# A change to a kernel

A Trainium2 kernel in Tile for eight cores. Each change is traced through the code before it is run; then its result is given, and at the end why.

## The inputs

From the reference program:

~~~python
kernel_name = 'mk_xattn_ffn_d1_seqx_r8_ecbbb5'
~~~

The reference program's inputs, by name, type and shape, before any split over the cores:

~~~text
x: bfloat16 [64, 128, 128]
ctx_768: bfloat16 [64, 77, 96]
L0_xattn_Wq: bfloat16 [128, 1024]
L0_xattn_Wk: bfloat16 [96, 1024]
L0_xattn_Wv: bfloat16 [96, 1024]
L0_xattn_Wo: bfloat16 [1024, 128]
L0_xattn_bo: bfloat16 [128]
L0_ffn_w_gate: bfloat16 [512, 128]
L0_ffn_w_up: bfloat16 [512, 128]
L0_ffn_w_down: bfloat16 [128, 512]
~~~

## The kernel

This version passes the check below.

~~~python
import concourse.bass as bass
import concourse.replica_groups as rg
from concourse import mybir
from concourse.masks import make_identity
BF = mybir.dt.bfloat16
F16 = mybir.dt.float16
F32 = mybir.dt.float32
ALU = mybir.AluOpType
ACTF = mybir.ActivationFunctionType
AX = mybir.AxisListType
ET = mybir.EngineType
ALL = ("core_a", "core_b", "hbm")
G = 4
NK = 77
RND = 1536.0
def input_shard_spec():
    return {"x": (ALL, None, None), "ctx_768": (ALL, None, None)}
def peer(arm, logical):
    node = arm.node_id_4
    dst = rg.logical_to_physical_core_id(logical % 128, node)
    a = rg.CoreAddress.from_physical(dst)
    return a.pnc, a.rid, rg.get_dma_mask_from_physical(arm.pa.phys, dst)
def arrivals(arm):
    base, node = arm.logical - arm.logical % 8, arm.node_id_4
    me = rg.logical_to_physical_core_id(base % 128, node)
    return sum(
        rg.get_dma_mask_from_physical(rg.logical_to_physical_core_id((base + r) % 128, node), me).bit_count()
        for r in range(1, 8)
    )
def kernel(tc, ins, outs):
    nc = tc.nc
    out = outs[0]
    V, A, P, T, S = nc.vector, nc.scalar, nc.gpsimd, nc.tensor, nc.sync
    from contextlib import ExitStack
    with ExitStack() as es:
        cst = es.enter_context(tc.sbuf_pool(name="cst", bufs=1))
        wk = es.enter_context(tc.sbuf_pool(name="wk", bufs=3))
        ps = es.enter_context(tc.psum_pool(name="ps", bufs=2))
        recv = [cst.tile([128, 7, 256], BF, name=f"recv{g}") for g in range(G)]
        x_sb = cst.tile([128, G, 2, 128], BF, name="x_sb")
        ctx_sb = cst.tile([128, 5, 96], BF, name="ctx_sb")
        wq_sb = cst.tile([128, 1024], BF, name="wq_sb")
        wk_sb = cst.tile([96, 1024], BF, name="wk_sb")
        wv_sb = cst.tile([96, 1024], BF, name="wv_sb")
        wo_sb = cst.tile([128, 8, 128], BF, name="wo_sb")
        bo_sb = cst.tile([128, 128], BF, name="bo_sb")
        wf_sb = cst.tile([128, 3, 512], BF, name="wf_sb")
        x_v = ins["x"].rearrange("(g b) t d -> g (b t) d", g=G).rearrange("g (p j) d -> p g j d", j=2)
        c_v = ins["ctx_768"].rearrange("b k c -> (b k) c")
        S.dma_start(out=x_sb[:, 0:1], in_=x_v[:, 0:1])
        A.dma_start(out=ctx_sb[:, 0:4], in_=c_v[0:512].rearrange("(c p) d -> p c d", p=128))
        A.dma_start(out=ctx_sb[0:104, 4], in_=c_v[512:616])
        S.dma_start(out=wk_sb[:], in_=ins["L0_xattn_Wk"][:, :])
        S.dma_start(out=wq_sb[:], in_=ins["L0_xattn_Wq"][:, :])
        A.dma_start(out=wv_sb[:], in_=ins["L0_xattn_Wv"][:, :])
        S.dma_start(out=x_sb[:, 1:G], in_=x_v[:, 1:G])
        S.dma_start(out=wo_sb[:], in_=ins["L0_xattn_Wo"].rearrange("(c p) o -> p c o", p=128))
        P.memset(bo_sb[:], 0.0)
        S.dma_start(out=bo_sb[0:1, :], in_=ins["L0_xattn_bo"].rearrange("(o d) -> o d", o=1))
        S.dma_start(out=wf_sb[:, 0], in_=ins["L0_ffn_w_gate"].rearrange("(p c) d -> p (c d)", c=4))
        S.dma_start(out=wf_sb[:, 1], in_=ins["L0_ffn_w_up"].rearrange("(p c) d -> p (c d)", c=4))
        S.dma_start(out=wf_sb[:, 2], in_=ins["L0_ffn_w_down"][:, :])
        idb = cst.tile([128, 128], BF, name="idb")
        make_identity(nc, idb[:])
        idh = cst.tile([128, 128], F16, name="idh")
        one0 = cst.tile([128, 128], BF, name="one0")
        V.memset(one0[:], 1.0)
        onef = cst.tile([128, 128], F32, name="onef")
        P.memset(onef[:], 1.0)
        mhalf = cst.tile([128, G, 2], F32, name="mhalf")
        V.memset(mhalf[:], -0.5)
        wake = cst.tile([128, 1], F32, name="wake")
        A.activation(wake[:], one0[:, 0:1], ACTF.Exp)
        xnT = cst.tile([128, G, 256], BF, name="xnT")
        ctxT = cst.tile([96, 616], BF, name="ctxT")
        QT = cst.tile([128, G, 8, 256], BF, name="QT")
        KT = cst.tile([128, G, 8, 154], BF, name="KT")
        VV = cst.tile([NK, 8, 16, 66], BF, name="VV")
        P.memset(VV[:, :, :, 64:65], 1.0)
        P.tensor_copy(idh[:], idb[:])
        den = cst.tile([128, 8, 2, 2, 4], F32, name="den")
        x1 = cst.tile([128, G, 2, 128], F32, name="x1")
        wgu = cst.tile([128, 2, 512], BF, name="wgu")
        wd = cst.tile([128, 4, 128], BF, name="wd")
        xo = cst.tile([128, G, 256], BF, name="xo")
        ot = cst.tile([128, G, 8, 2, 2, 64], BF, name="ot")
        mv1 = cst.tile([128, G, 2, 2], F32, name="mv1")
        rs1 = cst.tile([128, G, 2], F32, name="rs1")
        nb1 = cst.tile([128, G, 2], F32, name="nb1")
        def evac(eng, dst, src):
            if eng is A:
                A.copy(dst, src)
            else:
                V.tensor_copy(dst, src)
        def stats(dst, src, nm):
            st = wk.tile([128, 2, 6], F32, name=f"st_{nm}", tag="st")
            for j in range(2):
                V.bn_stats(st[:, j], src[:, j])
                V.bn_aggr(dst[:, j], st[:, j])
        def ln1_rows(gs):
            for g in range(gs.start, gs.stop):
                stats(mv1[:, g], x_sb[:, g], f"a{g}")
            V.tensor_scalar(rs1[:, gs], mv1[:, gs, :, 1], 1e-5, None, ALU.add)
            P.tensor_tensor(rs1[:, gs], rs1[:, gs], mhalf[:, gs], ALU.pow)
            V.scalar_tensor_tensor(nb1[:, gs], mv1[:, gs, :, 0], -1.0, rs1[:, gs], ALU.mult, ALU.mult)
        def ln1_apply(g, eng):
            xn = wk.tile([128, 2, 128], BF, name=f"xn{g}", tag="xn")
            for j in range(2):
                eng.tensor_scalar(xn[:, j], x_sb[:, g, j], rs1[:, g, j:j + 1], nb1[:, g, j:j + 1], ALU.mult, ALU.add)
            pt = ps.tile([128, 2, 128], BF, name=f"xt{g}", tag="sm")
            for j in range(2):
                T.transpose(pt[:, j], xn[:, j], idb[:])
            V.tensor_copy(xnT[:, g], pt[:].rearrange("p j t -> p (j t)"))
        def ctx_t():
            pt = ps.tile([96, 616], BF, name="ctxT_ps", tag="sm")
            for c in range(5):
                n = 128 if c < 4 else 104
                T.transpose(pt[:, c * 128:c * 128 + n], ctx_sb[0:n, c], idb[0:n, 0:n])
            V.tensor_copy(ctxT[:], pt[:])
        def qt(g, c, eng):
            pq = ps.tile([128, 2, 256], F32, name=f"q{g}{c}", tag="sm")
            for i in range(2):
                T.matmul(pq[:, i], wq_sb[:, bass.ts(2 * c + i, 128)], xnT[:, g], start=True, stop=True)
            evac(eng, QT[:, g, 2 * c:2 * c + 2], pq[:])
        def kt(g, c, eng):
            n = 3 if c < 2 else 2
            pk = ps.tile([128, 3, 154], F32, name=f"k{g}{c}", tag="sm")
            for i in range(n):
                T.matmul(pk[:, i], wk_sb[:, bass.ts(3 * c + i, 128)], ctxT[:, g * 154:(g + 1) * 154], start=True, stop=True)
            evac(eng, KT[:, g, 3 * c:3 * c + n], pk[:, 0:n])
        def vv(b, i, eng):
            pv = ps.tile([NK, 512], F32, name=f"v{b}{i}", tag="sm")
            T.matmul(pv[:], ctxT[:, b * NK:(b + 1) * NK], wv_sb[:, bass.ts(i, 512)], start=True, stop=True)
            evac(eng, VV[:, b, 8 * i:8 * i + 8, 0:64], pv[:].rearrange("k (h d) -> k h d", d=64))
        pts, ons, pTs = {}, {}, {}
        def scores(n):
            b, c = divmod(n, 2)
            g, hb = divmod(b, 2)
            sp = [ps.tile([NK, 4, 128], F32, name=f"s{n}{s}", tag="s", bufs=3) for s in range(2)]
            for i in range(4):
                for s in range(2):
                    pr = 4 * c + i
                    rows = slice(64 * s, 64 * s + 64)
                    T.matmul(
                        sp[s][:, i].rearrange("k (j p) -> k j p", j=2),
                        KT[rows, g, pr, hb * NK:(hb + 1) * NK],
                        QT[rows, g, pr].rearrange("d (j h p) -> d j h p", j=2, h=2)[:, :, hb],
                        start=True, stop=True,
                    )
            pt = wk.tile([NK, 2, 4, 128], BF, name=f"p{n}", tag="pt")
            for s in range(2):
                A.activation(pt[:, s], sp[s][:], ACTF.Exp, scale=0.125)
            pts[n] = pt
        def heads_out(n):
            b, c = divmod(n, 2)
            pt = pts.pop(n)
            o = ps.tile([128, 2, 512], F32, name=f"o{n}", tag="o", bufs=1)
            for i in range(4):
                for s in range(2):
                    T.matmul(o[:, s, bass.ts(i, 65)], pt[:, s, i], VV[:, b, 2 * (4 * c + i) + s, 0:65], start=True, stop=True)
            ov = o[:, :, 0:260].rearrange("p s (i e) -> p s i e", e=65)
            V.reciprocal(den[:, b, c], ov[:, :, :, 64])
            on = wk.tile([128, 4, 2, 64], BF, name=f"on{n}", tag="on")
            V.tensor_tensor(
                on[:].rearrange("p i s d -> p s i d"), ov[:, :, :, 0:64],
                den[:, b, c].unsqueeze(3).to_broadcast([128, 2, 4, 64]), ALU.mult,
            )
            ons[n] = on
        def heads_t(n):
            b, c = divmod(n, 2)
            g, hb = divmod(b, 2)
            on = ons.pop(n)
            if c == 0:
                pTs[b] = ps.tile([128, 8, 2, 64], BF, name=f"oT{b}", tag="pT", bufs=1)
            pT = pTs[b]
            for i in range(4):
                T.transpose(pT[:, 4 * c + i].rearrange("p j t -> p (j t)"), on[:, i].rearrange("p s d -> p (s d)"), idb[:])
            if c == 1:
                V.tensor_copy(ot[:, g, :, :, hb], pT[:])
                pTs.pop(b)
        def wo(g):
            y = ps.tile([128, 2, 128], F32, name=f"y{g}", tag="sm")
            for j in range(2):
                for pr in range(8):
                    T.matmul(y[:, j], ot[:, g, pr, j].rearrange("p h t -> p (h t)"), wo_sb[:, pr], start=pr == 0, stop=False)
                T.matmul(y[:, j], one0[:], bo_sb[:], start=False, stop=True)
            V.tensor_tensor(x1[:, g], y[:], x_sb[:, g], ALU.add)
        asum = cst.tile([128, 3], F32, name="asum")
        wm = cst.tile([128, 3], F32, name="wm")
        wr = cst.tile([128, 3], F32, name="wr")
        t1s = []
        def ternary_a():
            V.tensor_reduce(asum[:], wf_sb[:], AX.X, ALU.add, apply_absolute_value=True)
            msum = ps.tile([128, 3], F32, name="msum", tag="sm")
            T.matmul(msum[:], onef[:], asum[:], start=True, stop=True)
            V.tensor_scalar(wm[:], msum[:], 1.0 / 65536, 1e-5, ALU.mult, ALU.max)
            V.reciprocal(wr[:], wm[:])
            for w in range(3):
                t0 = wk.tile([128, 512], F32, name=f"t0{w}", tag="t0")
                P.tensor_scalar(t0[:], wf_sb[:, w], wr[:, w:w + 1], 1.0, ALU.mult, ALU.min)
                t1 = wk.tile([128, 512], F16, name=f"t1{w}", tag="t1")
                P.tensor_scalar(t1[:], t0[:], -1.0, RND, ALU.max, ALU.add)
                t1s.append(t1)
        def ternary_b(w):
            t1 = t1s[w]
            pw = ps.tile([128, 4, 128], F16, name=f"pw{w}", tag="sm")
            for c in range(4):
                src = t1[:, bass.ts(c, 128)] if w < 2 else t1[:].rearrange("o (p c) -> o c p", c=4)[:, c]
                T.transpose(pw[:, c], src, idh[:])
            dst = wgu[:, w] if w < 2 else wd[:].rearrange("p c o -> p (c o)")
            V.tensor_scalar(dst, pw[:].rearrange("p c o -> p (c o)"), -RND, None, ALU.add)
        cs, fs, dqs, hqs, dhs = {}, {}, {}, {}, {}
        def ffn_a(g):
            mv = wk.tile([128, 2, 2], F32, name=f"mvf{g}", tag="mv")
            stats(mv, x1[:, g], f"f{g}")
            rs = wk.tile([128, 2], F32, name=f"rsf{g}", tag="rs")
            V.tensor_scalar(rs[:], mv[:, :, 1], 1e-5, None, ALU.add)
            c = wk.tile([128, 2, 128], F32, name=f"c{g}", tag="c", bufs=4)
            for j in range(2):
                P.tensor_scalar(c[:, j], x1[:, g, j], -1.0, mv[:, j, 0:1], ALU.mult, ALU.add)
            P.tensor_tensor(rs[:], rs[:], mhalf[:, g], ALU.pow)
            cs[g], fs[g] = c, rs
        def ffn_b(g):
            c, rs = cs[g], fs[g]
            am = wk.tile([128, 2], F32, name=f"am{g}", tag="am")
            V.tensor_reduce(am[:], c[:], AX.X, ALU.max, apply_absolute_value=True)
            an = wk.tile([128, 2], F32, name=f"an{g}", tag="an", bufs=4)
            V.tensor_tensor(an[:], am[:], rs[:], ALU.mult)
            V.tensor_scalar(an[:], an[:], 1e-5, None, ALU.max)
            ri = wk.tile([128, 2], F32, name=f"ri{g}", tag="ri")
            V.reciprocal(ri[:], an[:])
            f = wk.tile([128, 2], F32, name=f"f{g}", tag="f", bufs=4)
            V.scalar_tensor_tensor(f[:], ri[:], -127.0, rs[:], ALU.mult, ALU.mult)
            dq = wk.tile([128, 2, 2], F32, name=f"dq{g}", tag="dq", bufs=4)
            for w in range(2):
                P.tensor_scalar(dq[:, w], an[:], wm[:, w:w + 1], 1.0 / 127, ALU.mult, ALU.mult)
            fs[g], dqs[g] = f, dq
        qs, qTs, pus, sgs, hTs = {}, {}, {}, {}, {}
        def quant_x(t):
            g, j = divmod(t, 2)
            q = wk.tile([128, 128], F16, name=f"q{t}", tag="q")
            P.tensor_scalar(q[:], cs[g][:, j], fs[g][:, j:j + 1], RND, ALU.mult, ALU.add)
            qs[t] = q
        def codes_t(t):
            pq = ps.tile([128, 128], F16, name=f"pq{t}", tag="sm")
            T.transpose(pq[:], qs.pop(t)[:], idh[:])
            qT = wk.tile([128, 128], BF, name=f"qT{t}", tag="qT")
            A.activation(qT[:], pq[:], ACTF.Copy, bias=-RND)
            qTs[t] = qT
        def gate_up(t):
            g, j = divmod(t, 2)
            qT = qTs.pop(t)
            pg = ps.tile([128, 512], F32, name=f"pg{t}", tag="s", bufs=3)
            T.matmul(pg[:], qT[:], wgu[:, 0], start=True, stop=True)
            pu = ps.tile([128, 512], F32, name=f"pu{t}", tag="s", bufs=3)
            T.matmul(pu[:], qT[:], wgu[:, 1], start=True, stop=True)
            sg = wk.tile([128, 512], F32, name=f"sg{t}", tag="sg")
            A.activation(sg[:], pg[:], ACTF.Silu, scale=dqs[g][:, 0, j:j + 1])
            pus[t], sgs[t] = pu, sg
        def hidden(t):
            g, j = divmod(t, 2)
            dq = dqs[g]
            h = wk.tile([128, 512], F32, name=f"h{t}", tag="h")
            V.tensor_tensor(h[:], sgs.pop(t)[:], pus.pop(t)[:], ALU.mult)
            ah = wk.tile([128, 1], F32, name=f"ah{t}", tag="ah")
            V.tensor_reduce(ah[:], h[:], AX.X, ALU.max, apply_absolute_value=True)
            th = wk.tile([128, 1], F32, name=f"th{t}", tag="th")
            V.tensor_scalar(th[:], ah[:], dq[:, 1, j:j + 1], 1e-5, ALU.mult, ALU.max)
            rh = wk.tile([128, 1], F32, name=f"rh{t}", tag="rh")
            V.reciprocal(rh[:], th[:])
            fh = wk.tile([128, 1], F32, name=f"fh{t}", tag="fh")
            V.tensor_scalar(fh[:], rh[:], dq[:, 1, j:j + 1], 127.0, ALU.mult, ALU.mult)
            hq = wk.tile([128, 512], F16, name=f"hq{t}", tag="hq")
            P.tensor_scalar(hq[:], h[:], fh[:], RND, ALU.mult, ALU.add)
            dh = wk.tile([128, 1], F32, name=f"dh{t}", tag="dh")
            P.tensor_scalar(dh[:], th[:], wm[:, 2:3], 1.0 / 127, ALU.mult, ALU.mult)
            hqs[t], dhs[t] = hq, dh
        def hidden_t(t):
            hq = hqs.pop(t)
            ph = ps.tile([128, 4, 128], F16, name=f"ph{t}", tag="pT", bufs=1)
            for k in range(4):
                T.transpose(ph[:, k], hq[:, bass.ts(k, 128)], idh[:])
            hT = wk.tile([128, 4, 128], BF, name=f"hT{t}", tag="hTs")
            A.activation(hT[:], ph[:], ACTF.Copy, bias=-RND)
            hTs[t] = hT
        def down(t):
            g, j = divmod(t, 2)
            hT = hTs.pop(t)
            py = ps.tile([128, 128], F32, name=f"py{t}", tag="o", bufs=1)
            for k in range(4):
                T.matmul(py[:], hT[:, k], wd[:, k], start=k == 0, stop=k == 3)
            V.scalar_tensor_tensor(xo[:, g, bass.ts(j, 128)], py[:], dhs.pop(t)[:], x1[:, g, j], ALU.mult, ALU.add)
        warm = ps.tile([128, 8, 128], BF, name="warm", tag="sm")
        for i in range(24):
            T.transpose(warm[:, i % 8], idb[:], idb[:])
        es.enter_context(tc.manual_schedule(engines={ET.PE, ET.Activation, ET.DVE, ET.Pool}))
        ctx_t()
        ln1_rows(slice(0, 1))
        kt(0, 0, A)
        kt(0, 1, A)
        kt(0, 2, A)
        vv(0, 0, A)
        vv(0, 1, A)
        ln1_apply(0, V)
        qt(0, 0, V)
        qt(0, 1, A)
        scores(0)
        ln1_rows(slice(1, G))
        qt(0, 2, V)
        qt(0, 3, A)
        vv(1, 0, V)
        vv(1, 1, A)
        fill = []
        for g in range(1, G):
            fill += [
                [lambda g=g: ln1_apply(g, P), lambda g=g: kt(g, 0, A), lambda g=g: kt(g, 1, A)],
                [lambda g=g: kt(g, 2, V), lambda g=g: vv(2 * g, 0, A), lambda g=g: vv(2 * g, 1, A)],
                [lambda g=g: vv(2 * g + 1, 0, A), lambda g=g: qt(g, 0, A), lambda g=g: qt(g, 1, V)],
                [lambda g=g: vv(2 * g + 1, 1, A), lambda g=g: qt(g, 2, A), lambda g=g: qt(g, 3, A)],
            ]
        fill += [[], [], [], []]
        fill[2].append(ternary_a)
        fill[6].append(lambda: ternary_b(0))
        fill[8].append(lambda: ternary_b(1))
        fill[10].append(lambda: ternary_b(2))
        for g in range(G - 1):
            fill[4 * g + 6].append(lambda g=g: ffn_a(g))
            fill[4 * g + 7].append(lambda g=g: ffn_b(g))
        for n in range(16):
            if n < 15:
                scores(n + 1)
            if n > 0:
                heads_t(n - 1)
                if n % 4 == 0:
                    wo(n // 4 - 1)
            heads_out(n)
            for f in fill[n]:
                f()
        A.activation(wake[:], wake[:], ACTF.Silu)
        quant_x(0)
        quant_x(1)
        heads_t(15)
        codes_t(0)
        wo(3)
        gate_up(0)
        codes_t(1)
        ffn_a(3)
        gate_up(1)
        hidden(0)
        quant_x(2)
        quant_x(3)
        codes_t(2)
        ffn_b(3)
        o_v = out.rearrange("(r g b) t d -> g r (b t) d", r=8, g=G).rearrange("g r (p j) d -> g p r (j d)", j=2)
        with tc.collective(replica_groups=[list(range(8))], shared_outs=[r[:] for r in recv], sems=G) as cc:
            def send(g):
                for arm in tc.SwitchCoreId([ET.Pool, ET.SP]):
                    rank = arm.logical % 8
                    if rank == 0:
                        S.dma_start(out=o_v[g, :, 0], in_=xo[:, g])
                        cc.wait_entry_barrier(synchronizes=[recv[g][:]])
                        cc.wait_inc(cc.sems[g], arrivals(arm), acquire=[recv[g][:]])
                        S.dma_start(out=o_v[g, :, 1:8], in_=recv[g][:])
                    else:
                        pnc, rid, mask = peer(arm, arm.logical - rank)
                        cc.remote_dma(recv[g][:, rank - 1], xo[:, g], remote_sem=cc.sems[g],
                                      pid=pnc, routing_id=rid, dma_engine_mask=mask)
            for t in range(8):
                hidden_t(t)
                if t + 2 < 8:
                    gate_up(t + 2)
                if t + 1 < 8:
                    hidden(t + 1)
                if t + 4 < 8:
                    quant_x(t + 4)
                down(t)
                if t + 3 < 8:
                    codes_t(t + 3)
                if t % 2:
                    send(t // 2)
~~~

## The check

Each version is built for the chip and then run in the instruction-level simulator with its race detector on. The run must end, and the outputs must be finite and agree with the reference within bounds. A version can fail by a data race, a semaphore race, a deadlock, NaN or inf, wrong values, a read of memory that it has not written, or a refusal by the build. The simulator fills memory that was never written with NaN and refuses most reads of bytes that still belong to an earlier tile. Tile gives a tile its slot at its first write; tiles of one tag take their slots in the order in which the code first writes them, while other ready work may be reordered; a deadlock over slots is found when the kernel is built. The race detector takes semaphore waits and drains, with what follows from them, as order. Queue order serves between TensorE's matmuls and transposes, except in the row-tile case below; on another engine it does not order a compute instruction's write after an earlier compute instruction's read, whatever the distance. It also counts as data races, when nothing orders them, two engines on one PSUM bank and 32-partition quadrant, reads included; two matmuls from different row tiles of one tiling mode into one bank and quadrant; and two Pool instructions in which different Q7 cores both read or both write the same 16 partitions, the cores being counted from each operand's start partition. A wait on an engine's compute instruction covers its earlier compute instructions. Most reads of SBUF or PSUM bytes last written under another tensor's name are refused, padding included.

## Change 1, to the kernel above

~~~diff
--- before.py
+++ after.py
@@ -83,7 +83,7 @@
         wgu = cst.tile([128, 2, 512], BF, name="wgu")
         wd = cst.tile([128, 4, 128], BF, name="wd")
         xo = cst.tile([128, G, 256], BF, name="xo")
-        ot = cst.tile([128, G, 8, 2, 2, 64], BF, name="ot")
+        ot = cst.tile([128, G, 2, 8, 2, 64], BF, name="ot")
         mv1 = cst.tile([128, G, 2, 2], F32, name="mv1")
         rs1 = cst.tile([128, G, 2], F32, name="rs1")
         nb1 = cst.tile([128, G, 2], F32, name="nb1")
@@ -107,29 +107,29 @@
             xn = wk.tile([128, 2, 128], BF, name=f"xn{g}", tag="xn")
             for j in range(2):
                 eng.tensor_scalar(xn[:, j], x_sb[:, g, j], rs1[:, g, j:j + 1], nb1[:, g, j:j + 1], ALU.mult, ALU.add)
-            pt = ps.tile([128, 2, 128], BF, name=f"xt{g}", tag="sm")
+            pt = ps.tile([128, 2, 128], BF, name=f"xt{g}", tag="sm", bufs=3)
             for j in range(2):
                 T.transpose(pt[:, j], xn[:, j], idb[:])
             V.tensor_copy(xnT[:, g], pt[:].rearrange("p j t -> p (j t)"))
         def ctx_t():
-            pt = ps.tile([96, 616], BF, name="ctxT_ps", tag="sm")
+            pt = ps.tile([96, 616], BF, name="ctxT_ps", tag="sm", bufs=3)
             for c in range(5):
                 n = 128 if c < 4 else 104
                 T.transpose(pt[:, c * 128:c * 128 + n], ctx_sb[0:n, c], idb[0:n, 0:n])
             V.tensor_copy(ctxT[:], pt[:])
         def qt(g, c, eng):
-            pq = ps.tile([128, 2, 256], F32, name=f"q{g}{c}", tag="sm")
+            pq = ps.tile([128, 2, 256], F32, name=f"q{g}{c}", tag="sm", bufs=3)
             for i in range(2):
                 T.matmul(pq[:, i], wq_sb[:, bass.ts(2 * c + i, 128)], xnT[:, g], start=True, stop=True)
             evac(eng, QT[:, g, 2 * c:2 * c + 2], pq[:])
         def kt(g, c, eng):
             n = 3 if c < 2 else 2
-            pk = ps.tile([128, 3, 154], F32, name=f"k{g}{c}", tag="sm")
+            pk = ps.tile([128, 3, 154], F32, name=f"k{g}{c}", tag="sm", bufs=3)
             for i in range(n):
                 T.matmul(pk[:, i], wk_sb[:, bass.ts(3 * c + i, 128)], ctxT[:, g * 154:(g + 1) * 154], start=True, stop=True)
             evac(eng, KT[:, g, 3 * c:3 * c + n], pk[:, 0:n])
         def vv(b, i, eng):
-            pv = ps.tile([NK, 512], F32, name=f"v{b}{i}", tag="sm")
+            pv = ps.tile([NK, 512], F32, name=f"v{b}{i}", tag="sm", bufs=3)
             T.matmul(pv[:], ctxT[:, b * NK:(b + 1) * NK], wv_sb[:, bass.ts(i, 512)], start=True, stop=True)
             evac(eng, VV[:, b, 8 * i:8 * i + 8, 0:64], pv[:].rearrange("k (h d) -> k h d", d=64))
         pts, ons, pTs = {}, {}, {}
@@ -160,29 +160,23 @@
                     T.matmul(o[:, s, bass.ts(i, 65)], pt[:, s, i], VV[:, b, 2 * (4 * c + i) + s, 0:65], start=True, stop=True)
             ov = o[:, :, 0:260].rearrange("p s (i e) -> p s i e", e=65)
             V.reciprocal(den[:, b, c], ov[:, :, :, 64])
-            on = wk.tile([128, 4, 2, 64], BF, name=f"on{n}", tag="on")
+            if c == 0:
+                ons[b] = wk.tile([128, 2, 4, 2, 64], BF, name=f"on{b}", tag="on")
             V.tensor_tensor(
-                on[:].rearrange("p i s d -> p s i d"), ov[:, :, :, 0:64],
+                ons[b][:, c].rearrange("p i s d -> p s i d"), ov[:, :, :, 0:64],
                 den[:, b, c].unsqueeze(3).to_broadcast([128, 2, 4, 64]), ALU.mult,
             )
-            ons[n] = on
-        def heads_t(n):
-            b, c = divmod(n, 2)
-            g, hb = divmod(b, 2)
-            on = ons.pop(n)
-            if c == 0:
-                pTs[b] = ps.tile([128, 8, 2, 64], BF, name=f"oT{b}", tag="pT", bufs=1)
-            pT = pTs[b]
-            for i in range(4):
-                T.transpose(pT[:, 4 * c + i].rearrange("p j t -> p (j t)"), on[:, i].rearrange("p s d -> p (s d)"), idb[:])
             if c == 1:
-                V.tensor_copy(ot[:, g, :, :, hb], pT[:])
-                pTs.pop(b)
+                g, hb = divmod(b, 2)
+                S.dma_start_transpose(
+                    out=ot[:, g, hb].rearrange("p r j t -> p r (j t)"),
+                    in_=ons.pop(b)[:].rearrange("p c i s d -> p (c i s d)"),
+                )
         def wo(g):
-            y = ps.tile([128, 2, 128], F32, name=f"y{g}", tag="sm")
+            y = ps.tile([128, 2, 128], F32, name=f"y{g}", tag="sm", bufs=3)
             for j in range(2):
                 for pr in range(8):
-                    T.matmul(y[:, j], ot[:, g, pr, j].rearrange("p h t -> p (h t)"), wo_sb[:, pr], start=pr == 0, stop=False)
+                    T.matmul(y[:, j], ot[:, g, :, pr, j], wo_sb[:, pr], start=pr == 0, stop=False)
                 T.matmul(y[:, j], one0[:], bo_sb[:], start=False, stop=True)
             V.tensor_tensor(x1[:, g], y[:], x_sb[:, g], ALU.add)
         asum = cst.tile([128, 3], F32, name="asum")
@@ -191,19 +185,18 @@
         t1s = []
         def ternary_a():
             V.tensor_reduce(asum[:], wf_sb[:], AX.X, ALU.add, apply_absolute_value=True)
-            msum = ps.tile([128, 3], F32, name="msum", tag="sm")
+            msum = ps.tile([128, 3], F32, name="msum", tag="sm", bufs=3)
             T.matmul(msum[:], onef[:], asum[:], start=True, stop=True)
             V.tensor_scalar(wm[:], msum[:], 1.0 / 65536, 1e-5, ALU.mult, ALU.max)
             V.reciprocal(wr[:], wm[:])
             for w in range(3):
-                t0 = wk.tile([128, 512], F32, name=f"t0{w}", tag="t0")
-                P.tensor_scalar(t0[:], wf_sb[:, w], wr[:, w:w + 1], 1.0, ALU.mult, ALU.min)
                 t1 = wk.tile([128, 512], F16, name=f"t1{w}", tag="t1")
-                P.tensor_scalar(t1[:], t0[:], -1.0, RND, ALU.max, ALU.add)
+                P.tensor_scalar(t1[:], wf_sb[:, w], wr[:, w:w + 1], RND, ALU.mult, ALU.add)
+                P.tensor_scalar(t1[:], t1[:], RND + 1.0, RND - 1.0, ALU.min, ALU.max)
                 t1s.append(t1)
         def ternary_b(w):
             t1 = t1s[w]
-            pw = ps.tile([128, 4, 128], F16, name=f"pw{w}", tag="sm")
+            pw = ps.tile([128, 4, 128], F16, name=f"pw{w}", tag="sm", bufs=3)
             for c in range(4):
                 src = t1[:, bass.ts(c, 128)] if w < 2 else t1[:].rearrange("o (p c) -> o c p", c=4)[:, c]
                 T.transpose(pw[:, c], src, idh[:])
@@ -242,7 +235,7 @@
             P.tensor_scalar(q[:], cs[g][:, j], fs[g][:, j:j + 1], RND, ALU.mult, ALU.add)
             qs[t] = q
         def codes_t(t):
-            pq = ps.tile([128, 128], F16, name=f"pq{t}", tag="sm")
+            pq = ps.tile([128, 128], F16, name=f"pq{t}", tag="sm", bufs=3)
             T.transpose(pq[:], qs.pop(t)[:], idh[:])
             qT = wk.tile([128, 128], BF, name=f"qT{t}", tag="qT")
             A.activation(qT[:], pq[:], ACTF.Copy, bias=-RND)
@@ -277,7 +270,7 @@
             hqs[t], dhs[t] = hq, dh
         def hidden_t(t):
             hq = hqs.pop(t)
-            ph = ps.tile([128, 4, 128], F16, name=f"ph{t}", tag="pT", bufs=1)
+            ph = ps.tile([128, 4, 128], F16, name=f"ph{t}", tag="sm", bufs=3)
             for k in range(4):
                 T.transpose(ph[:, k], hq[:, bass.ts(k, 128)], idh[:])
             hT = wk.tile([128, 4, 128], BF, name=f"hT{t}", tag="hTs")
@@ -290,7 +283,7 @@
             for k in range(4):
                 T.matmul(py[:], hT[:, k], wd[:, k], start=k == 0, stop=k == 3)
             V.scalar_tensor_tensor(xo[:, g, bass.ts(j, 128)], py[:], dhs.pop(t)[:], x1[:, g, j], ALU.mult, ALU.add)
-        warm = ps.tile([128, 8, 128], BF, name="warm", tag="sm")
+        warm = ps.tile([128, 8, 128], BF, name="warm", tag="sm", bufs=3)
         for i in range(24):
             T.transpose(warm[:, i % 8], idb[:], idb[:])
         es.enter_context(tc.manual_schedule(engines={ET.PE, ET.Activation, ET.DVE, ET.Pool}))
@@ -310,40 +303,40 @@
         qt(0, 3, A)
         vv(1, 0, V)
         vv(1, 1, A)
-        fill = []
+        ln1_apply(1, P)
+        fill = [[] for n in range(16)]
         for g in range(1, G):
-            fill += [
-                [lambda g=g: ln1_apply(g, P), lambda g=g: kt(g, 0, A), lambda g=g: kt(g, 1, A)],
-                [lambda g=g: kt(g, 2, V), lambda g=g: vv(2 * g, 0, A), lambda g=g: vv(2 * g, 1, A)],
-                [lambda g=g: vv(2 * g + 1, 0, A), lambda g=g: qt(g, 0, A), lambda g=g: qt(g, 1, V)],
-                [lambda g=g: vv(2 * g + 1, 1, A), lambda g=g: qt(g, 2, A), lambda g=g: qt(g, 3, A)],
-            ]
-        fill += [[], [], [], []]
+            fill[4 * g - 4] += [lambda g=g: kt(g, 0, A), lambda g=g: kt(g, 1, V), lambda g=g: kt(g, 2, A)]
+            fill[4 * g - 3] += [lambda g=g: vv(2 * g, 0, A), lambda g=g: vv(2 * g, 1, V), lambda g=g: qt(g, 0, A)]
+            fill[4 * g - 2] += [lambda g=g: vv(2 * g + 1, 0, A), lambda g=g: qt(g, 1, V), lambda g=g: qt(g, 2, A)]
+            fill[4 * g - 1] += [lambda g=g: vv(2 * g + 1, 1, A), lambda g=g: qt(g, 3, V)]
         fill[2].append(ternary_a)
-        fill[6].append(lambda: ternary_b(0))
-        fill[8].append(lambda: ternary_b(1))
-        fill[10].append(lambda: ternary_b(2))
+        fill[3].append(lambda: ln1_apply(2, P))
+        fill[7].append(lambda: ln1_apply(3, P))
+        fill[12].append(lambda: ternary_b(0))
+        fill[13].append(lambda: ternary_b(1))
+        fill[14].append(lambda: ternary_b(2))
         for g in range(G - 1):
-            fill[4 * g + 6].append(lambda g=g: ffn_a(g))
-            fill[4 * g + 7].append(lambda g=g: ffn_b(g))
+            fill[4 * g + 6] += [lambda: None] * (3 - len(fill[4 * g + 6])) + [lambda g=g: wo(g)]
+            fill[4 * g + 7].append(lambda g=g: ffn_a(g))
+            if 4 * g + 8 < 16:
+                fill[4 * g + 8].append(lambda g=g: ffn_b(g))
         for n in range(16):
+            f = fill[n] + [lambda: None] * 3
             if n < 15:
                 scores(n + 1)
-            if n > 0:
-                heads_t(n - 1)
-                if n % 4 == 0:
-                    wo(n // 4 - 1)
+            f[0]()
             heads_out(n)
-            for f in fill[n]:
-                f()
+            for u in f[1:]:
+                u()
         A.activation(wake[:], wake[:], ACTF.Silu)
+        ffn_b(2)
         quant_x(0)
         quant_x(1)
-        heads_t(15)
         codes_t(0)
-        wo(3)
         gate_up(0)
         codes_t(1)
+        wo(3)
         ffn_a(3)
         gate_up(1)
         hidden(0)
~~~

### Trace

1. Hunks in order.
 - `ot` becomes `[128, G, 2, 8, 2, 64]`, with the half `hb` ahead of the pair index.
 - All "sm" tiles get `bufs=3`.
 - `heads_t` and its PSUM tile `oT` (tag "pT") go. `on` becomes one tile per batch, `[128, 2, 4, 2, 64]`, and `S.dma_start_transpose` fills `ot[:, g, hb]`.
 - `wo` takes `ot[:, g, :, pr, j]` as its stationary operand.
 - `ternary_a` drops `t0`: it rounds into fp16 `t1`, then clips in place.
 - `ph` moves from tag "pT" to "sm".
 - `fill` is re-planned. `ln1_apply`, `ternary_b`, `wo`, `ffn_a` and `ffn_b` move, and `fill[n][0]` runs before `heads_out(n)`.
 - The tail order changes: `ffn_b(2)` is added and `wo(3)` comes after `codes_t(1)`.

2. PSUM space. Before: "sm" 2, "s" 3, "o" 2 (`[128, 2, 512]` F32 is 4 KiB) and "pT" 1, which is 8 banks. After: 3 + 3 + 2 = 8. The largest "sm" tiles are `q` (2·256·4 = 2048 B), `v` (2048 B) and `warm` (8·128·2 = 2048 B), one bank each; `ph` is 1024 B. The tiles `xt`, `ctxT_ps`, `q`, `k`, `v`, `y`, `msum`, `pw`, `pq`, `ph` and `warm` all carry `bufs=3`, so no declaration of the tag disagrees. The 8 banks fit.

3. SBUF space. `on` grows from 1024 B to 2048 B per slot (+3 KiB over three slots), while `t0` gave 3·2048 B back. `ot` keeps its size.

4. Does the transpose put each value where `wo` wants it? In `scores` the free axis of a tile is `(j p)`, 2·64 queries, so row q of `o` and `on` is (j, t). Columns of `on` flatten as `(c i s d)`: block r = 4c+i is the pair, and within it s·64+d. The DMA's input is `[128, 1024]` and its output `[128, 8, 128]`. Transposing each 128-column block gives out[s·64+d, r, j·64+t]. The destination `ot[:, g, hb].rearrange("p r j t -> p r (j t)")` has exactly these indices. The old code's transpose of `on[:, i]` also put (s d) on partitions and (j t) on the free axis. The meanings agree, given that the call treats blocks this way; its builder text is not printed.

5. Is the transpose legal? The Trainium skill's DMA page asks for HWDGE, an SBUF destination, a 2-byte dtype, partitions in multiples of 16 and 32-byte alignment. Here the issuer is `S`, the dtype is BF, there are 128 partitions, and destination offsets are g·4096 + hb·2048 bytes. An SBUF source is listed there too. All eight transposes come from SP, so two transposing streams never meet.

6. What about transposes beside remote writes? The same skill warns of a hang when a core's transposes overlap remote writes that close a cycle. The sends start at t = 1 with `xo[:, 0]`, after the eighth transpose was issued in `heads_out(15)`. `xo[:, 0]` itself does not depend on batch 7, but Tile serializes transposes against remote-DMA sends. Data flows only toward rank 0. Entry-barrier signals could travel the other way, and their timing is not printed; a Tile-level fault does not follow from the lines.

7. `wo`'s stationary operand. `ot[:, g, :, pr, j]` is `[128, 2, 64]`: h steps 8·2·64 = 1024 elements, t steps 1, so column h·64+t. Dim 0 alone supplies partitions, and the 16-bit step limit holds. The result row (h t) equals the old `rearrange("p h t -> p (h t)")`. Contraction row s·64+d under pair `pr` matches `wo_sb[:, pr]`. The moving operand in `scores` is already multi-dimensional. Whether the builder takes a 3-D stationary is not printed; an operand in the hardware form, as the SBUF page describes it, has room for these step/count pairs.

8. Who orders `on` and `ot`? `on{b}` is first written at `heads_out(2b)` (c = 0) and finished at c = 1; the transpose then reads the whole tile. Both writes are on V, and Tile emits the wait for the DMA. `wo(g)` reads both halves through tracked `ot`. With 3 slots, batch 3 waits for batch 0's transpose, which depends only on `heads_out(1)`. SP is not under `manual_schedule`, and earlier SP loads need only DRAM and, for `bo_sb`, Pool's memset. No cycle appears.

9. The `fill` plan: are keys and queries ready?
 - Trip 0: `scores(1)`, `kt(1,0)`, `heads_out(0)`, `kt(1,1)`, `kt(1,2)`.
 - Trip 1 runs `vv(2,0)`, `vv(2,1)`, `qt(1,0)`; trip 2 runs `vv(3,0)`, `qt(1,1)`, `qt(1,2)`, `ternary_a`.
 - Trip 3 opens with `scores(4)`: it needs pairs 0..3, from `qt(1,0)` and `qt(1,1)`. `scores(5)` in trip 4 needs pairs 4..7; `qt(1,3)` came in trip 3.
 - `heads_out(4)` and `heads_out(6)` need `vv(2,*)` and `vv(3,*)`, finished in trips 1 and 3.
 - For g = 3: `qt(3,0)` in trip 9, `qt(3,1)` and `qt(3,2)` in 10, `qt(3,3)` in 11; `scores(12)` opens trip 11 and `scores(13)` trip 12. `vv(7,1)` in trip 11 precedes `heads_out(14)`.
 - `xnT`: `ln1_apply(1, P)` before the loop, 2 in trip 3 before `qt(2,0)` in trip 5, 3 in trip 7 before `qt(3,0)` in trip 9.
 `rs1` and `nb1` for g ≥ 1 come from `ln1_rows(slice(1, G))` after `scores(0)`. Nothing is read before its writer.

10. The moved FFN work. `fill[6]` and `fill[10]` already hold 3 entries, so `wo(0)` and `wo(1)` follow; `fill[14]` holds `ternary_b(2)` plus 2 pads, then `wo(2)`. `wo(0)` in trip 6 follows `heads_out(3)`; `wo(2)` follows `heads_out(11)`. `ffn_a` is in trips 7, 11, 15; `ffn_b(0)` and `ffn_b(1)` in 8 and 12; the bound `4 * g + 8 < 16` skips g = 2, and `ffn_b(2)` follows the loop. `wo(3)`, `ffn_a(3)`, `ffn_b(3)` keep their order. `fs[2]` becomes `f` before `quant_x(4)`. `rs` has 3 slots, freed for g = 3 by `ffn_b(0)`.

11. Ternary values. `wf*wr + 1536` into fp16 rounds to integers, since fp16 steps by 1 between 1024 and 2048; clipping to 1535..1537 afterwards gives the same code as clipping to ±1 first. The second instruction reads and writes the same elements of `t1`, all from partition 0, so each Q7 core keeps its own partitions, and Tile supplies the wait on the first. Three `t1` slots hold all three until trips 12..14. `gate_up(0)` comes after `ternary_b(0)` and `ternary_b(1)`.

12. Slot cycles on PSUM. Each "sm" tile's consumer is written right after its producer. `ph` is read by `hT` at once, and `codes_t`, `wo` and `hidden_t` each release theirs in written order. "s" and "o" keep their patterns: `py0` waits for V's reads of `o15`. A sequential run in written order is feasible, so the build meets no cycle. No two engines share a bank through different tiles.

13. Weighing. No fault was established. The riskiest new access is the SBUF-to-SBUF transpose into `ot[:, g, hb]`, closed by the matching `(c i s d)` and `(j t)` orders and by SP being an HWDGE issuer. Left over are builder acceptance of its 3-D output and of the 3-D stationary operand. The forecast is that the version passes.

Verdict before the run: it passes the check (chance of passing: 77 in 100).

### Result

The version was refused by the build.

~~~text
AssertionError: matmul: the stationary operand (lhsT) lowers to [[8192, 128], [1024, 2], [1, 64]], which must be a [K, M] pattern with exactly one free dimension (got 3 dims including the partition dim); slice or rearrange lhsT so its free dims merge (the compiler back end: "RHS AP can only have one free dimension")
~~~

## Trying a fix

The message refuses a stationary operand with two free dimensions. Its partition step 8192 is 4·2·8·2·64, the row of the new `ot`; [1024, 2] and [1, 64] are `h` and `t` in `ot[:, g, :, pr, j]`. The change moved the half ahead of the pair, so one half is 8·2·64 = 1024 elements from the next and cannot merge with 64 tokens. The old `(h t)` view was contiguous. Step 7 left this acceptance open. A repair has to give each matmul one free dimension and keep output rows `(h t)`. Taking each half as its own 64-column stationary, into partitions 64h to 64h+63 of `y`, does that without touching the transpose, whose destination keeps 128 contiguous elements per block. The bias row must follow each half. The other printed stationary operands have one free dimension.

~~~diff
--- before.py
+++ after.py
@@ -176,7 +176,9 @@
             y = ps.tile([128, 2, 128], F32, name=f"y{g}", tag="sm", bufs=3)
             for j in range(2):
-                for pr in range(8):
-                    T.matmul(y[:, j], ot[:, g, :, pr, j], wo_sb[:, pr], start=pr == 0, stop=False)
-                T.matmul(y[:, j], one0[:], bo_sb[:], start=False, stop=True)
+                for h in range(2):
+                    yh = y[64 * h:64 * h + 64, j]
+                    for pr in range(8):
+                        T.matmul(yh, ot[:, g, h, pr, j], wo_sb[:, pr], start=pr == 0, stop=False)
+                    T.matmul(yh, one0[:, 0:64], bo_sb[:], start=False, stop=True)
             V.tensor_tensor(x1[:, g], y[:], x_sb[:, g], ALU.add)
         asum = cst.tile([128, 3], F32, name="asum")
~~~

`ot[:, g, h, pr, j]` is 128 partitions by 64 contiguous columns, so the refusal goes. Outputs start at partitions 0 and 64, legal column tiles; all contractions use 128 rows, so no row tiles differ. Each group of nine matmuls closes before the next starts, and the halves lie in different quadrants. No space is added. The remaining risk is what the refusal hid: the block order of the DMA transpose, its ordering beside the sends, or a race in the new schedule. Chance of passing: 72 in 100.

The patched version passed the check.

The run confirms that 64-column stationary slices of `ot` are accepted, and that the DMA transposes, their block order and the new schedule pass the check; the patched version was not run on a chip. The patch cures the fault and adds no wait. It gives up the 128-column stationary: `wo` now writes 36 matmuls per group instead of 18. No other place needs mending.

## Why change 1 failed

For a matmul without DoubleRow, the rule comes from the build's message: its stationary operand is a [K, M] pattern whose free part must merge into a single dim. Before the change, `ot` kept the half index directly outside the 64 tokens, so `rearrange("p h t -> p (h t)")` merged the two into one run of 128 elements of step 1. That layout protected `wo`.

On a chip. The build refuses this version, so no program exists and nothing reaches a chip.

The trace in hindsight. Step 7 had the fault in hand and missed it. It computed the right strides and left the builder's acceptance open, but it let the operand pass because the SBUF page's hardware form has room for several step/count pairs. The forecast in step 13 that the version passes was false. That form describes operands in general; the builder's limit on the stationary operand is narrower. Step 7 also leaned on the moving operand in `scores`, which is a different role.

The printed code gave a warning: the removed line merged its dims with `rearrange("p h t -> p (h t)")`, and the transposes in the removed `heads_t` flattened `on[:, i]` too. Step 13 named the operand's acceptance as left over but still ranked the DMA transpose riskier.

The first build stopped before the transpose's block order in step 4 could be tested. The patched version keeps that transpose as written and passes, so step 4's reading holds in the check.

To carry over. When a change reorders a buffer that feeds a matmul's stationary operand, work out the slice's step/count pairs and check that all free dims merge into one; a multi-dimensional moving operand proves nothing about it.
